# A change to a kernel

A Trainium2 kernel in raw Bass. Each change is traced through the code before it is run; then its result is given, and at the end why.

## The inputs

From the reference program:

~~~python
kernel_name = 'mk_conv_attn_hybrid_d2_conv_nchw512_r4_e61d72'
~~~

The reference program's inputs, by name, type and shape:

~~~text
x: float32 [32, 128, 32, 32]
L0_conv_norm_w: float32 [128]
L0_conv_norm_b: float32 [128]
L0_conv_qkv_w: float32 [384, 128]
L0_conv_qkv_b: float32 [384]
L0_conv_proj_w: float32 [128, 128]
L0_conv_proj_b: float32 [128]
L1_attn_wq_s: float32 [128, 128]
L1_attn_wk_s: float32 [128, 128]
L1_attn_wv_r: float32 [128, 32]
L1_attn_wq_r: float32 [128, 128]
L1_attn_wk_ret: float32 [16, 16]
L1_attn_w_out: float32 [128, 128]
L1_ffn_qidx: int32 [128, 128]
L1_ffn_scales: float32 [1024]
L1_ffn_W: float32 [128, 128]
~~~

## The kernel

This version passes the check below. Parts that the changes do not touch are left out, as marked.

~~~python
from contextlib import ExitStack
import numpy as np
import concourse.bass as bass
from concourse import mybir
F32 = mybir.dt.float32
F32R = mybir.dt.float32r
I32 = mybir.dt.int32
ALU = mybir.AluOpType
ACT = mybir.ActivationFunctionType
AXIS = mybir.AxisListType
P = 128
HALF = 512
HEADS = 8
HEAD_DIM = 16
RETRIEVERS = 2
PAIRS = HEADS // 2
GROUP = 4
QUAD = 32
ROWS = 64
STACK = 3 * HEAD_DIM
GROUPS_L0 = 8
EPS = 1e-5
EXP_ARG_MAX = 80.0
# ... lines 24 to 28 left out
VECTOR_LINKS = 36
BANKS = 6
VECTOR_LOAD = {"turn_den": 0.4, "gate_arg": 2.2, "retrieve": 1.6, "out1": 3.5, "ffn": 2, "ln2_stats": 1.5,
               "ln1_stats": 1.5, "ln1_apply": 0.3, "ln2_apply": 0.3, "q0": 2.2, "k0": 2.2, "q1": 2, "k1": 2,
               "x_tokens": 2, "value0": 1.2, "max0": 2, "norm_stats": 2}
LAST_STEP_LOAD = 8
TENSOR_LOAD = {"den": 1.8, "turn_den": 0.9, "turn_u": 0.5, "rqk": 1.7, "mixed_channels": 0.9, "out1": 1.7, "ln2_channels": 0.9,
               "ffn": 1.7, "result": 0.9, "score0": 0.9, "value0": 1.75, "ln1_channels": 0.9, "q1": 1.7, "k1": 1.7,
               "rv": 1.7, "q0": 1.7, "k0": 1.7, "v0": 1.7, "max0": 0.45, "x_tokens": 0.9, "max_rows0": 0.9,
               "max_rows1": 0.45, "values": 0.95}
VALUES_AT = 0.3
SCORES_AT = 0.08
SCORES_SPREAD = 0.18
AHEAD = {"TAIL": -1, "HEAD": 0, "FRONT": 1, "NEXT": 2}
def banks_of(stage):
    return {
        "norm_group_mean": 1, "norm_group_var": 1, "q0": 2, "k0": 2, "v0": 2, "max0": 2, "max_rows0": 2,
        "score0": 1, "x_tokens": 2, "value0": 1, "ln1_channels": 2, "q1": 2, "k1": 2, "rv": 2,
        "scores": 1, "max1": 1, "max_rows1": 1, "rqk": 2, "den": 1, "mixed_channels": 2, "out1": 2,
        "ln2_channels": 2, "ffn": 2, "result": 2,
    }.get(stage, 0)
def schedule():
    steps = [[] for _ in range(32)]
    def put(step, image, stage, arg=0):
        steps[step].append((image, stage, arg))
    for phase in range(4):
        start = 8 * ((phase + 1) % 4)
        image = "HEAD" if phase < 3 else "TAIL"
        put(start + 1, image, "evict_u", phase)
        put(start + 1, image, "den", phase)
        turn = start + (2 if phase == 3 else 3)
        put(turn, image, "turn_den", phase)
        put(turn, image, "turn_u", phase)
        put(turn, image, "gate_arg", phase)
        put(turn + 1, image, "gate", phase)
        put(turn + 1, image, "retrieve", phase)
    put(1, "HEAD", "take_values")
    put(3, "HEAD", "rqk")
    put(4, "TAIL", "mixed_channels")
    put(5, "TAIL", "out1")
    put(5, "TAIL", "ln2_stats")
    for n in range(4):
        put(7 + n // 2, "TAIL", "ln2_apply", n)
        put(18, "FRONT", "ln1_apply", n)
    put(9, "TAIL", "ln2_channels")
    put(10, "TAIL", "ffn")
    put(12, "TAIL", "result")
    for n, step in enumerate((29, 30, 30, 31, 31, 0, 0, 1, 8, 9, 10, 11, 11, 12, 12, 13)):
        put(step, "NEXT" if step > 16 else "FRONT", "score0", n)
    for n, step in enumerate((2, 4, 6, 7, 13, 14, 15, 16)):
        put(step, "FRONT", "value0", n)
    put(16, "FRONT", "ln1_stats")
    put(19, "FRONT", "ln1_channels")
    put(20, "FRONT", "q1")
    put(21, "FRONT", "k1")
    put(23, "FRONT", "rv")
    put(15, "NEXT", "norm_stats")
    put(18, "NEXT", "norm_group_mean")
    put(19, "NEXT", "norm_group_var")
    put(20, "NEXT", "norm_apply")
    put(21, "NEXT", "q0")
    put(22, "NEXT", "k0")
    put(24, "NEXT", "v0")
    for n, step in enumerate((23, 23, 23, 24, 24, 25, 26, 26)):
        put(step, "NEXT", "max0", n)
    put(26, "NEXT", "x_tokens")
    put(28, "NEXT", "max_rows0")
    in_turn = []
    for phase in range(4):
        eight = range(8 * phase, 8 * phase + 8)
        ahead = (phase + 1) % 4
        image = "HEAD" if ahead else "FRONT"
        load = [sum(VECTOR_LOAD.get(stage, 0) for _, stage, _ in steps[step]) for step in eight]
        load[7] += LAST_STEP_LOAD
        count = [0] * 8
        for _ in range(16):
            least = min(range(8), key=lambda n: load[n] + count[n])
            count[least] += 2
        first = 0
        for n, step in enumerate(eight):
            maxima = [(image, "max1", (ahead, use)) for use in range(first, first + count[n])]
            first += count[n]
            early = [other for other in steps[step] if other[1] in ("gate", "evict_u", "take_values")]
            placed = [(0.0, one) for one in early]
            total = sum(TENSOR_LOAD.get(stage, 0) for _, stage, _ in steps[step]) or 1
            at = 0.0
            for one in steps[step]:
                if one[1] == "max_rows0":
                    placed.append((0.95, one))
                elif one[1] == "ln1_apply":
                    placed.append((0.1 + 0.22 * one[2], one))
                elif one[1] == "ln2_apply":
                    placed.append(((0.5, 0.65, 0.15, 0.35)[one[2]], one))
                elif one not in early:
                    placed.append((at / total, one))
                    at += TENSOR_LOAD.get(one[1], 0)
            behind = ("HEAD", "values", step - 1) if step else ("TAIL", "values", 31)
            placed.append((VALUES_AT if n else 0.02, behind))
            placed += [(SCORES_AT + SCORES_SPREAD * 2 * (m // 2), ("HEAD", "scores", (step, m))) for m in range(4)]
            end = 0.5 if n == 7 else 1.0
            placed += [(end * (m // 2 * 2 + 1) / len(maxima), one) for m, one in enumerate(maxima)]
            if n == 7:
                placed.append((0.55, (image, "max_rows1", ahead)))
            in_turn.append([one for _, one in sorted(placed, key=lambda item: item[0])])
    return in_turn
class Banks:
    def __init__(self):
        self.taken = 0
        self.looped = 0
    def take(self):
        bank, before = self.taken % BANKS, self.taken // BANKS + self.looped
        self.taken += 1
        return bank, before
    def skip(self, stage):
        self.taken += banks_of(stage)
class Links:
    def __init__(self, sem):
        self.sem = sem
        self.count = 0
        self.looped = 0
    def next(self):
        self.count += 1
        return self.count + self.looped
def wait(engine, sem, value):
    if not isinstance(value, int) or value > 0:
        engine.wait_ge(sem, value)
def in_order(engine, steps, images, stages, banks=None, links=None, first=None):
    def image_of(b, kinds):
        if first:
            first(b)
        for step in steps:
            for kind, stage, arg in step:
                if kind in kinds:
                    if stage in stages:
                        stages[stage](b + AHEAD[kind], arg)
                    elif banks:
                        banks.skip(stage)
    image_of(-2, ("NEXT",))
    image_of(-1, ("FRONT", "NEXT"))
    image_of(0, ("HEAD", "FRONT", "NEXT"))
    banks_per_image = sum(banks_of(stage) for step in steps for _, stage, _ in step)
    assert banks_per_image % BANKS == 0
    before = links.count if links else 0
    with engine.Fori(1, images - 2) as b:
        if banks:
            banks.looped = (b - 1) * (banks_per_image // BANKS)
# ... lines 175 to 177 left out
    if links:
        assert links.count - before == VECTOR_LINKS, links.count - before
        links.looped = (images - 4) * VECTOR_LINKS
    if banks:
        banks.looped = (images - 4) * (banks_per_image // BANKS)
    image_of(images - 2, ("HEAD", "TAIL", "FRONT"))
    image_of(images - 1, ("HEAD", "TAIL"))
    image_of(images, ("TAIL",))
def build(nc, x, norm_w, norm_b, qkv_w, qkv_b, proj_w, proj_b, wq_s, wk_s, wv_r, wq_r, wk_ret, w_out,
          qidx, scales, ffn_w, y):
    images, _, height, width = x.shape
    tokens = height * width
    tiles = tokens // P
    halves = tokens // HALF
    tiles_per_half = HALF // P
    scale0 = float(P) ** -0.5
    scale1 = float(HEAD_DIM) ** -0.5
    ring = 4
    phases = (HEADS // GROUP) * halves
    steps_per_image = phases * tiles
    adds = tiles - 2
    uses_per_phase = GROUP * tiles_per_half * halves
# ... lines 200 to 203 left out
    with ExitStack() as ctx:
        def sb(name, shape, dtype=F32):
            return ctx.enter_context(nc.sbuf_tensor(name, shape, dtype))
        def psum(name, shape):
            return ctx.enter_context(nc.psum_tensor(name, shape, F32))
        def sem(name):
            return ctx.enter_context(nc.semaphore(name))
        ps_u = psum("ps_u", [P, HALF])
        ps_tok = psum("ps_tok", [P, HALF])
        ps_bank = psum("ps_bank", [P, BANKS, HALF])
        ident = sb("ident", [P, P])
        group_mean = sb("group_mean", [P, P])
        ones = sb("ones", [P, P])
        first_row = sb("first_row", [P, P], F32R)
        p0 = sb("p0", [P, tiles, HALF])
        setup_tiles = p0[:, :, :].rearrange("p a (b n) -> p (a b) n", n=P)
        qkv_rows = setup_tiles[:, 0:3, :]
# ... lines 221 to 260 left out
        channels = sb("channels", [P, tokens])
        q_stack = sb("q_stack", [P, PAIRS, tokens], F32R)
        k_stack = sb("k_stack", [P, PAIRS, tokens], F32R)
        max_row1 = sb("max_row1", [QUAD, HALF], F32R)
# ... lines 265 to 297 left out
        with nc.Block() as block:
            @block.sync
            def _(sp):
                loads = [
                    (qkv_rows, qkv_w.rearrange("(t o) c -> o t c", o=P)),
# ... lines 303 to 310 left out
                for to, source in loads:
                    sp.dma_start(to, source).then_inc(weights_loaded, 16)
                with nc.allow_non_contiguous_dma(reason="384 biases, once"):
                    sp.dma_start(qkv_bias[:, :], qkv_b.rearrange("(t o) -> o t", o=P)).then_inc(weights_loaded, 16)
                sp.wait_ge(blocks_zeroed, 1)
                for h in range(HEADS):
                    rows = slice(h * HEAD_DIM, (h + 1) * HEAD_DIM)
                    sp.dma_start(wk_ret_blocks[rows, rows], wk_ret).then_inc(weights_loaded, 16)
            @block.gpsimd
            def _(pool):
                links = Links(pool_link)
                def link(instruction):
                    instruction.then_inc(links.sem, 1)
                    pool.wait_ge(links.sem, links.next())
# ... lines 325 to 344 left out
                link(pool.memset(lora, 0.0))
                for n, value in enumerate(NF4):
                    link(pool.tensor_scalar(lora_part, q_value, float(n), float(value),
                                            ALU.is_equal, ALU.mult))
# ... lines 349 to 354 left out
            def _(pe):
                scratch = ps_bank[:, 1:3, :].rearrange("p a n -> p (a n)")
                pe.wait_ge(pool_ready, 1)
                pe.wait_ge(weights_loaded, 16 * (14 + HEADS))
                for n, source in enumerate((qkv_rows[:, 0, :], qkv_rows[:, 1, :], proj_rows,
                                            ffn_rows, wq_r_sb, wk_ret_blocks)):
                    last = pe.transpose(scratch[:, n * P:(n + 1) * P], source, ident[:, :])
                last.then_inc(turned_filled, 1)
                pe.wait_ge(turned_ready, 1)
                pe.wait_ge(pool_ready, 2)
                for n, (left, right) in enumerate((
                        (qkv_rows[:, 2, :], turned[:, 0, :]),
                        (bias_v, turned[:, 0, :]),
# ... lines 368 to 372 left out
            def _(dve):
                links = Links(dve_setup)
                def link(instruction):
                    instruction.then_inc(links.sem, 1)
                    dve.wait_ge(links.sem, links.next())
# ... lines 378 to 381 left out
                dve.tensor_copy(first_row[:, :], ident[:, 0:1].broadcast_to([P, P]))
                for pair in range(PAIRS):
                    for rows in (slice(QUAD, 2 * QUAD), slice(3 * QUAD, 4 * QUAD)):
                        last = dve.tensor_copy(k_stack[rows, pair, :], ones[rows, 0:1].broadcast_to([QUAD, tokens]))
                last.then_inc(ones_rows_ready, 1)
                dve.wait_ge(weights_loaded, 16 * (14 + HEADS))
# ... lines 388 to 402 left out
        def all_images():
# ... lines 404 to 425 left out
            lo_ready = [sem(f"lo{n}_ready") for n in range(2)]
            v0_ready = sem("v0_ready")
            p0_ready = sem("p0_ready")
            x_used = sem("x_used")
            shift_ready = [sem(f"shift{n}_ready") for n in range(2)]
            normed_ready = [sem(f"normed{n}_ready") for n in range(2)]
            channels_ready = [sem(f"channels{n}_ready") for n in range(3)]
            rv_next_ready = sem("rv_next_ready")
            rv_ready = sem("rv_ready")
            p1_ready = sem("p1_ready")
            rows_moved = sem("rows_moved")
            p1_summed = sem("p1_summed")
            values_done = sem("values_done")
            u_evicted = sem("u_evicted")
            p_sum_used = sem("p_sum_used")
            den_evicted = sem("den_evicted")
            gate_arg_ready = sem("gate_arg_ready")
            gate_exp_ready = sem("gate_exp_ready")
            mixed_ready = sem("mixed_ready")
            result_ready = sem("result_ready")
            out_ready = sem("out_ready")
            maxed = [sem(f"maxed{n}") for n in range(2)]
            max_ready = [sem(f"max{n}_ready") for n in range(2)]
            max_row_ready = [sem(f"max_row{n}_ready") for n in range(2)]
            stacked = [sem(f"stacked{n}") for n in range(2)]
            def sync_program(sp):
                def load(b):
                    wait(sp, x_used, halves * b)
                    sp.dma_start(x_sb[:, :], x_dram[bass.ds(b, 1), :, :].rearrange("b c n -> (b c) n"))\
                      .then_inc(x_loaded, 16)
                def stack(b, group):
                    sp.wait_ge(lo_ready[1], 2 * halves * (b + 1))
                    wait(sp, p1_ready, GROUP * (steps_per_image * (b - 1) + (group + 1) * steps_per_image // 2))
                    for head in range(group * GROUP, (group + 1) * GROUP):
                        pair, side = divmod(head, 2)
                        source = slice(head * HEAD_DIM, (head + 1) * HEAD_DIM)
                        for part, (q_part, k_part) in enumerate(((q_hi, k_hi), (q_hi, k_lo), (q_lo, k_hi))):
                            rows = slice(side * ROWS + part * HEAD_DIM, side * ROWS + (part + 1) * HEAD_DIM)
                            sp.dma_start(q_stack[rows, pair, :].bitcast(F32), q_part[1][source, :].bitcast(F32))\
                              .then_inc(stacked[group], 16)
                            sp.dma_start(k_stack[rows, pair, :].bitcast(F32), k_part[1][source, :].bitcast(F32))\
                              .then_inc(stacked[group], 16)
                def move_rows(b, phase):
                    group, half = divmod(phase, halves)
                    sp.wait_ge(max_row_ready[1], phases * b + phase + 1)
                    for n in range(GROUP):
                        pair, side = divmod(group * GROUP + n, 2)
                        row = side * ROWS + STACK
                        sp.dma_start(q_stack[row:row + 1, pair, half * HALF:(half + 1) * HALF].bitcast(F32),
                                     max_row1[n:n + 1, :].bitcast(F32)).then_inc(rows_moved, 16)
                def store(b):
                    sp.wait_ge(out_ready, halves * (b + 1))
                    sp.dma_start(y_dram[bass.ds(b, 1), :, :].rearrange("b c n -> (b c) n"), out_sb[:, :])\
                      .then_inc(stored, 16)
                def hold(b):
                    sp.wait_ge(value0_added, tiles * (b + 1))
                    wait(sp, tokens_taken, 16 * b)
                    sp.dma_start(t_held[:, :, :], t_front[:, :, :]).then_inc(tokens_held, 16)
                def take(b):
                    sp.wait_ge(tokens_held, 16 * (b + 1))
                    wait(sp, out_ready, halves * b)
                    sp.dma_start(t_core[:, :, :], t_held[:, :, :]).then_inc(tokens_taken, 16)
                load(0)
                sp.wait_ge(ones_rows_ready, 1)
                load(1)
                hold(0)
                stack(0, 0)
                load(2)
                move_rows(0, 0)
                stack(0, 1)
                move_rows(0, 1)
                take(0)
                move_rows(0, 2)
                hold(1)
                stack(1, 0)
                move_rows(0, 3)
                load(3)
                move_rows(1, 0)
                with sp.Fori(1, images - 3) as b:
                    stack(b, 1)
                    move_rows(b, 1)
                    store(b - 1)
                    take(b)
                    move_rows(b, 2)
                    hold(b + 1)
                    stack(b + 1, 0)
                    move_rows(b, 3)
                    load(b + 3)
                    move_rows(b + 1, 0)
                for b in range(images - 3, images - 1):
                    stack(b, 1)
                    move_rows(b, 1)
                    store(b - 1)
                    take(b)
                    move_rows(b, 2)
                    hold(b + 1)
                    stack(b + 1, 0)
                    move_rows(b, 3)
                    move_rows(b + 1, 0)
                stack(images - 1, 1)
                move_rows(images - 1, 1)
                store(images - 2)
                take(images - 1)
                move_rows(images - 1, 2)
                move_rows(images - 1, 3)
                store(images - 1)
                sp.wait_ge(stored, 16 * (images + 1))
            def gpsimd_program(pool):
                def rstd0(b, arg):
                    pool.wait_ge(var_ready[0], b + 1)
                    pool.tensor_tensor(scale_shift0[:, 0:1], group0[:, 3:4], minus_half[:, 0:1], ALU.pow)\
                        .then_inc(rstd_ready[0], 1)
                def rstd_shift(n):
                    def stage(b, arg):
                        pool.wait_ge(var_ready[n + 1], b + 1)
                        pool.tensor_tensor(rstd1[:, n, :], var1[:, n, :], minus_half[:, 0:tiles], ALU.pow)\
                            .then_inc(rstd_ready[n + 1], 1)
                        pool.wait_ge(rstd_ready[n + 1], b + 1)
                        pool.tensor_tensor(shift1[:, n, :], mean1[:, n, :], rstd1[:, n, :], ALU.mult)\
                            .then_inc(shift_ready[n], 1)
                    return stage
                pool.memset(start_mark[:, :], 0.0).then_inc(stored, 16)
                def add_weights(b, step):
                    phase, key_tile = divmod(step, tiles)
                    if not 1 <= key_tile <= adds:
                        return
                    pool.wait_ge(p1_ready, GROUP * (steps_per_image * b + step + 1))
                    if key_tile == 1:
                        wait(pool, p_sum_used, phases * b + phase)
                    else:
                        pool.wait_ge(p1_summed, adds * (phases * b + phase) + key_tile - 1)
                    before = p1[:, (step - 1) % ring, :, :] if key_tile == 1 else p_sum[:, :, :]
                    pool.tensor_tensor(p_sum[:, :, :], before, p1[:, step % ring, :, :], ALU.add)\
                        .then_inc(p1_summed, 1)
                in_order(pool, steps, images, {"values": add_weights, "norm_group_var": rstd0,
                                               "ln1_stats": rstd_shift(0), "ln2_stats": rstd_shift(1)})
            def tensor_program(pe):
                banks = Banks()
                readers = []
                uses_before = []
                def open_bank(reader, value, *awaited):
                    bank, _ = banks.take()
                    if len(readers) >= BANKS and not any(readers[-BANKS][0] is sem for sem in awaited):
                        pe.wait_ge(*readers[-BANKS])
                    readers.append((reader, value))
                    return ps_bank[:, bank, :], bank_filled[bank]
                def first_of_image(b):
                    looped = not isinstance(b, int)
                    if looped or b == 0:
                        uses_before.append(len(readers))
                    if looped or b == images - 2:
                        image_0 = readers[slice(*uses_before)]
                        for reader, value in image_0[-BANKS:]:
                            each = sum(other is reader for other, _ in image_0)
                            readers.append((reader, value + (b - 1) * each))
                def group_mean_of(b, arg):
                    pe.wait_ge(moments_ready, b + 1)
                    out, filled = open_bank(spread_ready, 2 * (b + 1))
                    pe.matmul(out[:, 0:2], group_mean[:, :], moment0[:, :], start=True, stop=True)\
                      .then_inc(filled, 1)
                def group_var_of(b, arg):
                    pe.wait_ge(spread_ready, 2 * (b + 1))
                    out, filled = open_bank(var_ready[0], b + 1)
                    pe.matmul(out[:, 0:1], group_mean[:, :], spread0[:, :], start=True, stop=True)\
                      .then_inc(filled, 1)
                def project(weight, source, ready, count, reader, per_image, order):
                    def stage(b, arg):
                        pe.wait_ge(ready, count * (b + 1))
                        for half in range(halves):
                            out, filled = open_bank(reader, per_image * b + order + half + 1, ready)
                            pe.matmul(out, weight, source[:, half * HALF:(half + 1) * HALF],
                                      start=True, stop=True).then_inc(filled, 1)
                    return stage
                def project_tokens(weight, source, ready, count, reader):
                    def stage(b, arg):
                        pe.wait_ge(ready, count * (b + 1))
                        for half in range(halves):
                            out, filled = open_bank(reader, halves * b + half + 1, ready)
                            for i in range(tiles_per_half):
                                at = half * HALF + i * P
                                last = pe.matmul(out[:, i * P:(i + 1) * P], source[:, at:at + P], weight,
                                                 start=True, stop=True)
                            last.then_inc(filled, 1)
                    return stage
                def project_values(b, arg):
                    pe.wait_ge(channels_ready[0], halves * (b + 1))
                    for half in range(halves):
                        out, filled = open_bank(rv_next_ready, halves * b + half + 1, channels_ready[0])
                        for i in range(tiles_per_half):
                            at = (half * tiles_per_half + i) * P
                            last = pe.matmul(out[:, i * QUAD:i * QUAD + P], channels[:, at:at + P],
                                             wv_sb[:, :, :].rearrange("c a n -> c (a n)"), start=True, stop=True)
                        last.then_inc(filled, 1)
                def turn(source, ready, count, reader):
                    def stage(b, arg):
                        pe.wait_ge(ready, count * (b + 1))
                        for half in range(halves):
                            out, filled = open_bank(reader, halves * b + half + 1, ready)
                            for i in range(tiles_per_half):
                                last = pe.transpose(out[:, i * P:(i + 1) * P],
                                                    source[:, half * tiles_per_half + i, :], ident[:, :])
                            last.then_inc(filled, 1)
                    return stage
                def max0(b, i):
                    if i == 0:
                        pe.wait_ge(lo_ready[0], 2 * halves * (b + 1))
                    for half in range(halves):
                        out, filled = open_bank(maxed[0], halves * (tiles * b + i) + half + 1,
                                                *((lo_ready[0],) if i == 0 else ()))
                        pe.matmul(out, q_hi[0][:, i * P:(i + 1) * P], k_hi[0][:, half * HALF:(half + 1) * HALF],
                                  start=True, stop=True).then_inc(filled, 1)
                def max_rows0(b, arg):
                    pe.wait_ge(max_ready[0], b + 1)
                    for half in range(halves):
                        out, filled = open_bank(max_row_ready[0], halves * b + half + 1)
                        for i in range(tiles_per_half):
                            last = pe.transpose(out[0:QUAD, i * P:(i + 1) * P],
                                                max_cols0[:, half * tiles_per_half + i, :], ident[:, :])
                        last.then_inc(filled, 1)
                def score0(b, n):
                    half, key_tile = divmod(n, tiles)
                    if n == 0:
                        pe.wait_ge(max_row_ready[0], halves * (b + 1))
                    out, filled = open_bank(p0_ready, halves * tiles * b + n + 1, *((max_row_ready[0],) if n == 0 else ()))
                    keys, queries = slice(key_tile * P, (key_tile + 1) * P), slice(half * HALF, (half + 1) * HALF)
                    pe.matmul(out, k_hi[0][:, keys], q_hi[0][:, queries], start=True, stop=False)
                    pe.matmul(out, k_hi[0][:, keys], q_lo[0][:, queries], start=False, stop=False)
                    pe.matmul(out, first_row[:, :], max_row0[:, queries], start=False, stop=False)
                    pe.matmul(out, k_lo[0][:, keys], q_hi[0][:, queries], start=False, stop=True).then_inc(filled, 1)
# ... lines 655 to 667 left out
                def max1(b, arg):
                    phase, use = arg
                    group, q_half = divmod(phase, halves)
                    if use == 0:
                        pe.wait_ge(stacked[group], stack_incs * (b + 1))
                    i, two, half, side = use // (GROUP * halves), use // (2 * halves) % 2, use // 2 % halves, use % 2
                    pair, at = group * GROUP // 2 + two, (q_half * tiles_per_half + i) * P
                    rows = slice(side * ROWS, side * ROWS + STACK)
                    out, filled = open_bank(maxed[1], uses_per_phase * (phases * b + phase) + use + 1)
                    pe.matmul(out, q_stack[rows, pair, at:at + P],
                              k_stack[rows, pair, half * HALF:(half + 1) * HALF],
                              start=True, stop=True).then_inc(filled, 1)
                def max_rows1(b, phase):
                    pe.wait_ge(max_ready[1], phases * b + phase + 1)
                    out, filled = open_bank(max_row_ready[1], phases * b + phase + 1)
                    for i in range(tiles_per_half):
                        last = pe.transpose(out[0:QUAD, i * P:(i + 1) * P], max_cols1[:, i, :], ident[:, :])
                    last.then_inc(filled, 1)
                def scores(b, arg):
                    step, n = arg
                    phase, key_tile = divmod(step, tiles)
                    group, half = divmod(phase, halves)
                    queries, keys = slice(half * HALF, (half + 1) * HALF), slice(key_tile * P, (key_tile + 1) * P)
                    if key_tile == 0 and n == 0:
                        pe.wait_ge(rows_moved, row_incs * (phases * b + phase + 1))
                    out, filled = open_bank(p1_ready, GROUP * (steps_per_image * b + step) + n + 1)
                    pair, side = divmod(GROUP * group + n, 2)
                    rows = slice(side * ROWS, side * ROWS + STACK + 1)
                    pe.matmul(out, k_stack[rows, pair, keys], q_stack[rows, pair, queries], start=True, stop=True)\
                      .then_inc(filled, 1)
                def sum_values(b, step):
                    phase, key_tile = divmod(step, tiles)
                    if step == 0:
                        pe.wait_ge(rv_ready, b + 1)
                    if key_tile == 0:
                        wait(pe, u_evicted, phases * b + phase)
                    pe.wait_ge(p1_ready, GROUP * (steps_per_image * b + step + 1))
                    for n in range(GROUP):
                        last = pe.matmul(ps_u[n * QUAD:(n + 1) * QUAD, :], rv[:, key_tile, :],
                                         p1[:, step % ring, n, :], start=(key_tile == 0),
                                         stop=(key_tile == tiles - 1))
                    last.then_inc(values_done, 1)
                def den(b, phase):
                    pe.wait_ge(p1_summed, adds * (phases * b + phase + 1))
                    out, filled = open_bank(den_evicted, phases * b + phase + 1)
                    last_weights = p1[:, (phase * tiles + tiles - 1) % ring, :, :]
                    for source in (p_sum, last_weights):
                        for n in range(GROUP):
                            last = pe.matmul(out[n * QUAD:(n + 1) * QUAD, :], ones[:, 0:QUAD], source[:, n, :],
                                             start=(source is p_sum), stop=(source is last_weights))
                        last.then_inc(p_sum_used if source is p_sum else filled, 1)
                def turn_den(b, phase):
                    pe.wait_ge(den_evicted, phases * b + phase + 1)
                    wait(pe, mixed_ready, phases * b + phase)
                    for i in range(tiles_per_half):
                        last = pe.transpose(ps_tok[:, i * P:(i + 1) * P], den_sb[:, i * P:(i + 1) * P], ident[:, :])
                    last.then_inc(turned_den, 1)
                def turn_u(b, phase):
                    pe.wait_ge(u_evicted, phases * b + phase + 1)
                    pe.wait_ge(den_inv_ready, phases * b + phase + 1)
                    for i in range(tiles_per_half):
                        last = pe.transpose(ps_tok[:, i * P:(i + 1) * P], u_sb[:, i * P:(i + 1) * P], ident[:, :])
                    last.then_inc(turned_u, 1)
                stages = {
# ... lines 732 to 743 left out
                    "rqk": project_tokens(gate_w[:, :], channels, channels_ready[0], halves, rqk_ready),
                    "scores": scores, "values": sum_values, "den": den, "turn_den": turn_den, "turn_u": turn_u,
                    "mixed_channels": turn(mixed, mixed_ready, phases, channels_ready[1]),
                    "out1": project_tokens(w_out_sb[:, :], channels, channels_ready[1], halves, out1_added),
                    "ln2_channels": turn(work_tok, normed_ready[1], 4, channels_ready[2]),
                    "ffn": project_tokens(ffn_w_sb[:, :], channels, channels_ready[2], halves, result_ready),
                    "result": turn(t_core, result_ready, halves, out_ready),
                }
                in_order(pe, steps, images, stages, banks, first=first_of_image)
            def scalar_program(act):
                banks = Banks()
                def read_bank():
                    bank, before = banks.take()
                    act.wait_ge(bank_filled[bank], before + 1)
                    return ps_bank[:, bank, :]
                def halves_to(of_half, ready):
                    def stage(b, arg):
                        for half in range(halves):
                            bank = read_bank()
                            to, columns = of_half(half)
                            act.copy(to, columns(bank)).then_inc(ready, 1)
                    return stage
                def norm_group_mean(b, arg):
                    bank = read_bank()
                    act.activation(spread0[:, :], bank[:, 0:1], ACT.Square, scale=float(2 * halves), bias=minus_sum0[:, :])\
                       .then_inc(spread_ready, 1)
                    act.copy(group0[:, 0:1], bank[:, 0:1]).then_inc(group_read, 1)
                    act.activation(group0[:, 1:2], bank[:, 1:2], ACT.Identity, bias=eps_col[:, :])\
                       .then_inc(spread_ready, 1)
                def norm_group_var(b, arg):
                    bank = read_bank()
                    act.wait_ge(spread_ready, 2 * (b + 1))
                    act.activation(group0[:, 3:4], bank[:, 0:1], ACT.Identity, scale=1.0 / (2 * halves) ** 2,
                                   bias=group0[:, 1:2])\
                       .then_inc(var_ready[0], 1)
# ... lines 779 to 781 left out
                       .then_inc(apply_link, 1)
                    act.wait_ge(apply_link, 3 * b + 1)
                    act.wait_ge(group_read, b + 1)
                    act.activation(group0[:, 2:3], group0[:, 0:1], ACT.Identity, scale=scale_shift0[:, 1:2])\
                       .then_inc(apply_link, 1)
                    act.wait_ge(apply_link, 3 * b + 2)
                    act.activation(scale_shift0[:, 2:3], group0[:, 2:3], ACT.Identity, scale=-1.0,
                                   bias=norm_cols[:, 1:2]).then_inc(apply_link, 1)
                    act.wait_ge(apply_link, 3 * b + 3)
                    act.activation(work[:, :], x_sb[:, :], ACT.Identity, scale=scale_shift0[:, 1:2],
                                   bias=scale_shift0[:, 2:3]).then_inc(h_ready, 1)
                def upper_part(to, layer):
                    def stage(b, arg):
                        if layer:
                            for group in range(2):
                                wait(act, stacked[group], stack_incs * b)
                        for half in range(halves):
                            bank = read_bank()
                            at = slice(half * HALF, (half + 1) * HALF)
                            bias = 0.0 if layer else qkv_bias[:, (0 if to is q_hi[0] else 1):(1 if to is q_hi[0] else 2)]
                            act.activation(to[:, at], bank, ACT.Identity, bias=bias)\
                               .then_inc(hi_ready[layer], 1)
                    return stage
                def v0_part(half):
                    return (v0[:, half * tiles_per_half:(half + 1) * tiles_per_half, 0:P],
                            lambda bank: bank.rearrange("p (i c) -> p i c", c=P))
                def channels_part(half):
                    return channels[:, half * HALF:(half + 1) * HALF], lambda bank: bank
                def rv_values(b, arg):
                    for half in range(halves):
                        columns = read_bank()[:, 0:tiles_per_half * QUAD].rearrange("p (i n) -> p i n", n=QUAD)
                        act.copy(rv_next[:, half * tiles_per_half:(half + 1) * tiles_per_half, :], columns)\
                           .then_inc(rv_next_ready, 1)
                def score0(b, n):
                    if n % tiles == 0:
                        wait(act, value0_added, tiles_per_half * (halves * b + n // tiles))
                    act.activation(p0[:, n % tiles, :], read_bank(), ACT.Exp, scale=scale0).then_inc(p0_ready, 1)
                def max_rows0(b, arg):
                    for half in range(halves):
                        act.copy(max_row0[0:QUAD, half * HALF:(half + 1) * HALF], read_bank()[0:QUAD, :])\
                           .then_inc(max_row_ready[0], 1)
                def max_rows1(b, phase):
                    wait(act, rows_moved, row_incs * (phases * b + phase))
                    act.copy(max_row1[:, :], read_bank()[0:QUAD, :]).then_inc(max_row_ready[1], 1)
                def rqk_part(half):
                    return (rqk[:, half * tiles_per_half:(half + 1) * tiles_per_half, :],
                            lambda bank: bank.rearrange("p (i c) -> p i c", c=P))
                def normalise(n, source):
                    def stage(b, part):
                        if part == 0:
                            act.wait_ge(shift_ready[n], b + 1)
                        for i in range(part * tiles // 4, (part + 1) * tiles // 4):
                            last = act.activation(work_tok[:, i, :], source[:, i, :], ACT.Identity,
                                                  scale=rstd1[:, n, i:i + 1], bias=shift1[:, n, i:i + 1])
                        last.then_inc(normed_ready[n], 1)
                    return stage
                def take_values(b, arg):
                    act.wait_ge(rv_next_ready, halves * (b + 1))
                    wait(act, values_done, steps_per_image * b)
                    act.copy(rv[:, :, :], rv_next[:, :, :]).then_inc(rv_ready, 1)
                def weights(b, arg):
                    step, n = arg
                    done = steps_per_image * b + step
                    if n == 0:
                        wait(act, values_done, done - ring + 1)
                        phase, key_tile = divmod(step - ring, tiles)
                        if key_tile <= adds:
                            wait(act, p1_summed, adds * (phases * b + phase) + max(key_tile, 1))
                        else:
                            wait(act, den_evicted, phases * b + phase + 1)
                    act.activation(p1[:, step % ring, n, :], read_bank(), ACT.Exp, scale=scale1)\
                       .then_inc(p1_ready, 1)
                def evict_u(b, phase):
                    act.wait_ge(values_done, tiles * (phases * b + phase + 1))
                    act.copy(u_sb[:, :], ps_u[:, :]).then_inc(u_evicted, 1)
                def den(b, phase):
                    act.copy(den_sb[:, :], read_bank()).then_inc(den_evicted, 1)
                def gate(b, phase):
                    act.wait_ge(gate_arg_ready, phases * b + phase + 1)
                    act.activation(gate_exp[:, :, 0], gate_top[:, :], ACT.Exp, scale=-scale1)\
                       .then_inc(gate_exp_ready, 1)
                def result(b, arg):
                    act.wait_ge(stored, 16 * (b + 1))
                    for half in range(halves):
                        bank = read_bank()
                        act.copy(out_sb[:, half * HALF:(half + 1) * HALF], bank)\
                           .then_inc(out_ready, 1)
                stages = {
# ... lines 870 to 881 left out
                }
                in_order(act, steps, images, stages, banks)
            def vector_program(dve):
                banks, links = Banks(), Links(dve_link)
                def link(instruction):
                    instruction.then_inc(links.sem, 1)
                    dve.wait_ge(links.sem, links.next())
                def read_bank():
                    bank, before = banks.take()
                    dve.wait_ge(bank_filled[bank], before + 1)
                    return ps_bank[:, bank, :]
                def norm_stats(b, arg):
                    dve.wait_ge(x_loaded, 16 * (b + 1))
                    for half in range(halves):
                        dve.bn_stats(stat0[:, half, :], x_sb[:, half * HALF:(half + 1) * HALF])\
                           .then_inc(moment_link, 1)
                    dve.wait_ge(moment_link, halves * (b + 1))
                    dve.tensor_reduce(minus_sum0[:, :], stat0[:, :, 1:6:3], AXIS.XY, ALU.add, negate=True)
                    dve.bn_aggr(moment0[:, :], stat0[:, :, :]).then_inc(moments_ready, 1)
                def lower_part(hi, lo, layer):
                    def stage(b, arg):
                        order = 0 if hi is q_hi[layer] else halves
                        for half in range(halves):
                            bank = read_bank()
                            dve.wait_ge(hi_ready[layer], 2 * halves * b + order + half + 1)
                            at = slice(half * HALF, (half + 1) * HALF)
                            if layer:
                                last = dve.tensor_tensor(lo[:, at], bank, hi[:, at].bitcast(F32), ALU.subtract)
                            else:
                                bias = qkv_bias[:, 0:1] if hi is q_hi[0] else qkv_bias[:, 1:2]
                                last = dve.scalar_tensor_tensor(out=lo[:, at], in0=bank, scalar=bias,
                                                                in1=hi[:, at].bitcast(F32), op0=ALU.add,
# ... lines 914 to 916 left out
                def max0(b, i):
                    for half in range(halves):
                        dve.tensor_reduce(max_part0[:, i, half:half + 1], read_bank(), AXIS.X, ALU.max)\
                           .then_inc(maxed[0], 1)
                    if i == tiles - 1:
                        dve.wait_ge(maxed[0], halves * tiles * (b + 1))
                        dve.tensor_reduce(max_cols0[:, :, 0], max_part0[:, :, :], AXIS.X, ALU.max, negate=True)\
                           .then_inc(max_ready[0], 1)
                def max1(b, arg):
                    phase, use = arg
                    i, two, half, side = use // (GROUP * halves), use // (2 * halves) % 2, use // 2 % halves, use % 2
                    n = 2 * two + side
                    dve.tensor_reduce(max_part1[:, i, n, half:half + 1], read_bank(), AXIS.X, ALU.max)\
                       .then_inc(maxed[1], 1)
                    if use == uses_per_phase - 1:
                        dve.wait_ge(maxed[1], uses_per_phase * (phases * b + phase + 1))
                        dve.tensor_reduce(max_cols1[:, :, 0:GROUP], max_part1[:, :, :, :], AXIS.X, ALU.max,
                                          negate=True).then_inc(max_ready[1], 1)
                def x_tokens(b, arg):
                    wait(dve, tokens_held, 16 * b)
                    for half in range(halves):
                        bank = read_bank()
                        at = slice(half * tiles_per_half, (half + 1) * tiles_per_half)
                        dve.tensor_tensor(t_front[:, at, :], bank.rearrange("p (i c) -> p i c", c=P),
                                          token_bias[:, :].unsqueeze(1).broadcast_to([P, tiles_per_half, P]),
                                          ALU.add).then_inc(x_used, 1)
                def value0(b, i):
                    if i == 0:
                        dve.wait_ge(x_used, halves * (b + 1))
                    else:
                        dve.wait_ge(value0_added, tiles * b + i)
                        dve.bn_stats(stat1[:, 0, i - 1, :], t_front[:, i - 1, :])
# ... lines 949 to 956 left out
                def layer_norm_stats(n):
                    def stage(b, arg):
                        for i in range(tiles):
                            last = dve.bn_aggr(moment1[:, n, i, 0:2], stat1[:, n, i, :].rearrange("p (a c) -> p a c", a=1))
                        link(last)
                        dve.tensor_reduce(mean1[:, n, :], moment1[:, n, :, 0:1], AXIS.X, ALU.add, negate=True)
                        dve.tensor_reduce(var1[:, n, :], moment1[:, n, :, 1:3], AXIS.X, ALU.add)\
                           .then_inc(var_ready[n + 1], 1)
                    return stage
                def turn_den(b, phase):
                    dve.wait_ge(turned_den, phases * b + phase + 1)
                    den_rows = ps_tok[:, :].rearrange("p (m r) -> p m r", r=QUAD)[:, :, 0]
                    dve.reciprocal(den_inv[:, :], den_rows).then_inc(den_inv_ready, 1)
                u_rows = ps_tok[:, :].rearrange("p (m r) -> p m r", r=QUAD)
                wide = [P, tiles_per_half * GROUP, HEAD_DIM]
                def gate_arg(b, phase):
                    group, half = divmod(phase, halves)
                    if phase == 0:
                        dve.wait_ge(rqk_ready, halves * (b + 1))
                    dve.wait_ge(den_inv_ready, phases * b + phase + 1)
                    dve.wait_ge(turned_u, phases * b + phase + 1)
                    link(dve.tensor_tensor(u_rows, u_rows, den_inv[:, :].unsqueeze(2).broadcast_to(
                        [P, tiles_per_half * GROUP, QUAD]), ALU.mult))
# ... lines 980 to 986 left out
                def retrieve(b, phase):
                    group, half = divmod(phase, halves)
                    dve.wait_ge(gate_exp_ready, phases * b + phase + 1)
                    link(dve.tensor_reduce(gate_den[:, :], gate_exp[:, :, :], AXIS.X, ALU.add))
                    link(dve.reciprocal(gate_part[:, :], gate_den[:, :]))
# ... lines 992 to 1030 left out
            with nc.Block() as block:
                @block.sync
                def _(sp):
                    sync_program(sp)
                @block.gpsimd
                def _(pool):
                    gpsimd_program(pool)
                @block.tensor
                def _(pe):
                    tensor_program(pe)
                @block.scalar
                def _(act):
                    scalar_program(act)
                @block.vector
                def _(dve):
                    vector_program(dve)
        all_images()
_INS = ["x", "L0_conv_norm_w", "L0_conv_norm_b", "L0_conv_qkv_w", "L0_conv_qkv_b", "L0_conv_proj_w",
        "L0_conv_proj_b", "L1_attn_wq_s", "L1_attn_wk_s", "L1_attn_wv_r", "L1_attn_wq_r", "L1_attn_wk_ret",
        "L1_attn_w_out", "L1_ffn_qidx", "L1_ffn_scales", "L1_ffn_W"]
def kernel(**inputs):
# ... lines 1052 to 1055 left out
    for name in _INS:
        a = np.ascontiguousarray(inputs[name])
        arrays[f"in_{name}"] = a
        args.append(nc.dram_tensor(f"in_{name}", a.shape, mybir.dt.from_np(a.dtype), kind="ExternalInput").ap())
    shape = inputs["x"].shape
    args.append(nc.dram_tensor("out_y", shape, F32, kind="ExternalOutput").ap())
# ... lines 1062 to 1065 left out
~~~

## The check

Each version is built for the chip and then run in the instruction-level simulator with its race detector on. The run must end, and the outputs must be finite and agree with the reference within bounds. A version can fail by a data race, a semaphore race, a deadlock, NaN or inf, wrong values, a read of memory that it has not written, or a refusal by the build. The simulator fills memory that was never written with NaN and refuses most reads of bytes that still belong to an earlier tile.

## Change 1, to the kernel above

~~~diff
--- before.py
+++ after.py
@@ -122,11 +122,13 @@
                 elif one not in early:
                     placed.append((at / total, one))
                     at += TENSOR_LOAD.get(one[1], 0)
-            behind = ("HEAD", "values", step - 1) if step else ("TAIL", "values", 31)
-            placed.append((VALUES_AT if n else 0.02, behind))
+            if step % 2 == 0:
+                for late in (2, 1):
+                    behind = ("HEAD", "values", step - late) if step else ("TAIL", "values", 32 - late)
+                    placed.append((VALUES_AT if n else 0.02, behind))
             placed += [(SCORES_AT + SCORES_SPREAD * 2 * (m // 2), ("HEAD", "scores", (step, m))) for m in range(4)]
-            end = 0.5 if n == 7 else 1.0
-            placed += [(end * (m // 2 * 2 + 1) / len(maxima), one) for m, one in enumerate(maxima)]
+            placed += [(SCORES_AT + (SCORES_SPREAD * 2 * (m // 2 % 2) if n < 7 else 0), one)
+                       for m, one in enumerate(maxima)]
             if n == 7:
                 placed.append((0.55, (image, "max_rows1", ahead)))
             in_turn.append([one for _, one in sorted(placed, key=lambda item: item[0])])
@@ -465,14 +467,6 @@
                               .then_inc(stacked[group], 16)
                             sp.dma_start(k_stack[rows, pair, :].bitcast(F32), k_part[1][source, :].bitcast(F32))\
                               .then_inc(stacked[group], 16)
-                def move_rows(b, phase):
-                    group, half = divmod(phase, halves)
-                    sp.wait_ge(max_row_ready[1], phases * b + phase + 1)
-                    for n in range(GROUP):
-                        pair, side = divmod(group * GROUP + n, 2)
-                        row = side * ROWS + STACK
-                        sp.dma_start(q_stack[row:row + 1, pair, half * HALF:(half + 1) * HALF].bitcast(F32),
-                                     max_row1[n:n + 1, :].bitcast(F32)).then_inc(rows_moved, 16)
                 def store(b):
                     sp.wait_ge(out_ready, halves * (b + 1))
                     sp.dma_start(y_dram[bass.ds(b, 1), :, :].rearrange("b c n -> (b c) n"), out_sb[:, :])\
@@ -491,43 +485,27 @@
                 hold(0)
                 stack(0, 0)
                 load(2)
-                move_rows(0, 0)
                 stack(0, 1)
-                move_rows(0, 1)
                 take(0)
-                move_rows(0, 2)
                 hold(1)
                 stack(1, 0)
-                move_rows(0, 3)
                 load(3)
-                move_rows(1, 0)
                 with sp.Fori(1, images - 3) as b:
                     stack(b, 1)
-                    move_rows(b, 1)
                     store(b - 1)
                     take(b)
-                    move_rows(b, 2)
                     hold(b + 1)
                     stack(b + 1, 0)
-                    move_rows(b, 3)
                     load(b + 3)
-                    move_rows(b + 1, 0)
                 for b in range(images - 3, images - 1):
                     stack(b, 1)
-                    move_rows(b, 1)
                     store(b - 1)
                     take(b)
-                    move_rows(b, 2)
                     hold(b + 1)
                     stack(b + 1, 0)
-                    move_rows(b, 3)
-                    move_rows(b + 1, 0)
                 stack(images - 1, 1)
-                move_rows(images - 1, 1)
                 store(images - 2)
                 take(images - 1)
-                move_rows(images - 1, 2)
-                move_rows(images - 1, 3)
                 store(images - 1)
                 sp.wait_ge(stored, 16 * (images + 1))
             def gpsimd_program(pool):
@@ -821,8 +799,15 @@
                         act.copy(max_row0[0:QUAD, half * HALF:(half + 1) * HALF], read_bank()[0:QUAD, :])\
                            .then_inc(max_row_ready[0], 1)
                 def max_rows1(b, phase):
+                    group, half = divmod(phase, halves)
                     wait(act, rows_moved, row_incs * (phases * b + phase))
                     act.copy(max_row1[:, :], read_bank()[0:QUAD, :]).then_inc(max_row_ready[1], 1)
+                    act.wait_ge(max_row_ready[1], phases * b + phase + 1)
+                    for n in range(GROUP):
+                        pair, side = divmod(group * GROUP + n, 2)
+                        row = side * ROWS + STACK
+                        act.dma_start(q_stack[row:row + 1, pair, half * HALF:(half + 1) * HALF].bitcast(F32),
+                                      max_row1[n:n + 1, :].bitcast(F32)).then_inc(rows_moved, 16)
                 def rqk_part(half):
                     return (rqk[:, half * tiles_per_half:(half + 1) * tiles_per_half, :],
                             lambda bank: bank.rearrange("p (i c) -> p i c", c=P))
~~~

### Trace

1. Hunks in order.
 - `schedule`, values: each even step now places two `values` entries (step-2 and step-1; at step 0 the TAIL ones 30 and 31). Touches the `p1` ring, `ps_u`, `values_done`, `p1_summed`.
 - `schedule`, maxima: entry m sits at 0.08, or at 0.08 + 0.36 when `m // 2 % 2` is 1 and n < 7. At n = 7 all sit at 0.08. Touches `ps_bank`, `max_part1`, `maxed[1]`.
 - `sync_program`: `move_rows` and all its calls are removed, with its wait on `max_row_ready[1]`.
 - `scalar_program`, `max_rows1`: after the copy, ACT waits on `max_row_ready[1]` and issues four DMAs from `max_row1` into `q_stack` rows, adding to `rows_moved`.

2. Values. Step 2 emits 0 and 1, step 16 emits 14 and 15, step 30 emits 28 and 29, and step 0 emits TAIL 30 and 31. That is 16 even steps times 2 = 32, in ascending order. Does the ring of 4 still turn? `weights` at step s waits for `done - ring + 1`, the values of step s-4. For s = 7 that is step 3, emitted at step 4. For s = 8 it is step 4, emitted at step 6. Both precede in program order, so no cycle arises.

3. Neighbours of the values. `evict_u` for phase 0 sits at step 9 and needs values 0 to 7; 6 and 7 come at step 8. `sum_values` of step 8 waits on `u_evicted` and now sits at step 10, after `evict_u`. `take_values` at step 1 needs the previous image's value 31, placed at step 0. `den` at step 9 needs six adds, for steps 1 to 6, the last emitted on Pool at step 8. `weights` at step 11 waits on `den_evicted`, and `den` is at step 9. On Pool, `ln2_stats` at step 5 stands between values 3 and 4, and ACT needs add 4 only at step 8. This closes.

4. Row moves on ACT. The source: the copy increments `max_row_ready[1]`, and ACT waits for `phases * b + phase + 1` before the DMAs, so `max_row1` is written. The next overwrite waits for `rows_moved`. The removed queue order put the move behind `stack`'s wait on `p1_ready`. Is the old row still read by the last image's `scores`? `max1` use 0 waits on `stacked[group]`, whose DMAs follow that `p1_ready` wait. `max_ready[1]` follows every max1 use, and the bank ACT reads follows `max_ready[1]`. The chain orders the overwrite. The DMAs are plain copies from ACT, which the Trainium skill on DMA describes as the HWDGE path, and PE waits for the full `row_incs` total. This closes.

5. Maxima: how many per step? The loop gives 16 pairs, always to the least `load + count`. Images start with `image_of(-1, ("FRONT", "NEXT"))`, whose FRONT maxima fall in steps 24 to 31 (ahead = 0, image 0, phase 0). Vector loads:
 - 24: two max0 = 4
 - 25: 2
 - 26: two max0 and x_tokens = 6
 - 27: turn_den and gate_arg = 2.6
 - 28: retrieve = 1.6
 - 29 and 30: 0
 - 31: 0 + `LAST_STEP_LOAD` = 8

6. Picks by level are 0, 0, 1.6, 2, 2, 2, 2.6, 3.6, 4, 4, 4, 4, 4.6, 5.6: fourteen. Two more fall at level 6, and `min` takes the lowest index, giving steps 24 and 25. Counts for 24 to 31 are 4, 6, 0, 4, 6, 6, 6, 0, total 32. Step 31 gets none, so the n = 7 special case does not cover the end; the last maxima, uses 26 to 31, are in step 30, where n = 6.

7. Does the new placement keep ascending order in step 30? m = 0,1 gives 0.08; m = 2,3 gives 0.44; m = 4,5 gives `4 // 2 % 2 = 0`, so 0.08 again. The stable sort yields uses 26, 27, 30, 31, then 28, 29. The old positions rose with m.

8. DVE in that order. Uses 0 to 25 have incremented `maxed[1]` 26 times: step 25's inner permutation (4, 5, 8, 9, 6, 7) keeps the total. Uses 26, 27, 30 and 31 bring it to 30. At use 31, `if use == uses_per_phase - 1` holds (`uses_per_phase` = 4 * 4 * 2 = 32), so DVE executes `dve.wait_ge(maxed[1], 32)` for b = 0, phase 0. The missing two increments belong to uses 28 and 29, whose `tensor_reduce` stands later in DVE's own stream. No other printed line increments `maxed[1]`. DVE blocks on itself for ever, on any timing.

9. Does another phase or an earlier race pre-empt this? Steps 0 to 7 give counts 6, 6, 2, 4, 6, 2, 6, 0, so step 6 has the same order, but it comes later. For banks, use 6 in step 25 has the reader value 7 although it is the ninth increment, which looks like a weak wait. Question: can PE overwrite its bank before DVE has read it? Uses 8 and 9 opened earlier carry values 9 and 10, and PE waits for these before reopening use 6's and 7's banks. Value 10 covers both reads, so this weak wait gives no race.

10. Could PE hang earlier on that value 10? It would need six opens between use 9 and use 7. That would still be a hang, so the kind does not change. The omitted DVE lines cannot supply the missing increments ahead of the `max1` body, which is printed whole.

11. Weighing. The values batching and the ACT-issued row moves close on their waits. The reordering of six maxima in a step makes the final reduction of phase 0 of the first image wait for two reductions queued behind it. It is certain on every schedule and met in the prologue. The forecast is a deadlock.

Verdict before the run: it deadlocks (chance of passing: 3 in 100).

### Result

The version deadlocked.

~~~text
DeadlockException: Deadlock detected!
simulate(): machine quiescent with 28 timeline(s) still parked — deadlock:
  core 0 I-1525: parked on SemWait { wait: SyncWait { sync_type: semaphore, id: 168, ant_name: Some("maxed1"), wait_mode: sem_ge_imm, wait_value: Some(31), wait_reg: None }, receive_overhead_ns: 29 }
  core 0 I-296: parked on SemWait { wait: SyncWait { sync_type: semaphore, id: 125, ant_name: Some("value0_added"), wait_mode: sem_ge_imm, wait_value: Some(16), wait_reg: None }, receive_overhead_ns: 0 }
  core 0 I-601: parked on SemWait { wait: SyncWait { sync_type: semaphore, id: 155, ant_name: Some("p1_ready"), wait_mode: sem_ge_imm, wait_value: Some(8), wait_reg: None }, receive_overhead_ns: 35 }
  core 0 I-6631: parked on SemWait { wait: SyncWait { sync_type: semaphore, id: 116, ant_name: Some("bank4_filled"), wait_mode: sem_ge_imm, wait_value: Some(21), wait_reg: None }, receive_overhead_ns: 8 }
[cut]
~~~

## Trying a fix

Step 8 found it: DVE wants 32 on `maxed[1]` with 30 counted. The first line, parked on `maxed1` at 31, fits PE reopening use 30's bank; DVE's own line is likely cut. `m // 2 % 2` must become a split that rises with m, keeping both score slots.

~~~diff
--- before.py
+++ after.py
@@ -128,5 +128,5 @@
                     placed.append((VALUES_AT if n else 0.02, behind))
             placed += [(SCORES_AT + SCORES_SPREAD * 2 * (m // 2), ("HEAD", "scores", (step, m))) for m in range(4)]
-            placed += [(SCORES_AT + (SCORES_SPREAD * 2 * (m // 2 % 2) if n < 7 else 0), one)
+            placed += [(SCORES_AT + (SCORES_SPREAD * 2 * (m // 2 * 4 // len(maxima)) if n < 7 else 0), one)
                        for m, one in enumerate(maxima)]
             if n == 7:
~~~

For six maxima the slots become 0, 0, 0, 0, 1, 1, and for four 0, 0, 1, 1, so the stable sort keeps uses ascending and use 31 comes last with 32 increments due. Each slot holds as many maxima as before, and bank totals stay. The risk is a fault in the paired values or in the row moves from ACT that the early deadlock hid; their printed waits close. Chance of passing: 87 in 100.

The patched version passed the check.

The pass confirms that ascending maxima end this deadlock. The patch cures the fault: the reduction at `use == uses_per_phase - 1` is again issued last, with no wait added. It keeps both score slots and their number of maxima, so it gives up nothing but the alternation of pairs. No other printed place needs mending. The patched version was not run on a chip, and the batched values and ACT row moves were not tested alone.

## Why change 1 failed

The rule comes from `max1` itself: its final wait for all 32 increments assumes that use 31 is issued after every other use of its phase. Before the change the positions rose with m, and the stable sort kept the uses in order. A chip would hang too (not run), since the same DVE stream holds the wait before its increments. The Trainium skill's hang page names an unsatisfiable wait as such a cause.

The trace in hindsight. The forecast was right. Steps 6 to 8 decided it, and their counts and the stop at 30 recount correctly.

Step 5 says "Images start with `image_of(-1, ("FRONT", "NEXT"))`"; `image_of(-2, ("NEXT",))` comes first, though it contains no `max1`.

Step 10 says that a PE hang "would need six opens between use 9 and use 7"; five suffice, because the sixth open after use 9 waits before it fills. In step 25 of this prologue only use 6 lies between.

The weak wait of step 9 was closed, not named a fault; in the patched version the uses ascend again. That version keeps the batched values and the ACT-issued row moves, so the simulator's pass supports steps 2 to 4, for the simulator only.

To carry over. When a schedule gives positions by a formula and an index such as `use == uses_per_phase - 1` triggers a wait for all increments, compute the sorted order for every group size that occurs, above all that of the group that holds the trigger, here six, and check that the trigger comes last.
